# A change to a kernel

A Trainium2 kernel in Tile for eight cores. Each change is traced through the code before it is run; then its result is given, and at the end why.

## The inputs

From the reference program:

~~~python
kernel_name = 'mk_adaln_d1_jaxref_r4_e1a56e'
~~~

The reference program's inputs, by name, type and shape, before any split over the cores:

~~~text
L0_attn_x: bfloat16 [4, 2048, 256]
L0_attn_w_qkv: bfloat16 [256, 768]
L0_attn_w_proj: bfloat16 [256, 256]
L0_attn_b_proj: bfloat16 [256]
L0_ffn_gate_w: bfloat16 [8, 256]
L0_ffn_w_gate: bfloat16 [8, 256, 352]
L0_ffn_w_up: bfloat16 [8, 256, 352]
L0_ffn_w_down: bfloat16 [8, 352, 256]
L0_ffn_sw_gate: bfloat16 [256, 704]
L0_ffn_sw_up: bfloat16 [256, 704]
L0_ffn_sw_down: bfloat16 [704, 256]
L0_c: bfloat16 [4, 256]
L0_wmod: bfloat16 [256, 1536]
~~~

## The kernel

This version passes the check below. Parts that the changes do not touch are left out, as marked.

~~~python
import numpy as np
import concourse.bass as bass
import concourse.tile as tile
from concourse import mybir
BF = mybir.dt.bfloat16
F32 = mybir.dt.float32
I32 = mybir.dt.int32
A = mybir.ActivationFunctionType
OP = mybir.AluOpType
AX = mybir.AxisListType
S, D, H, HD = 2048, 256, 16, 16
E, F, FS = 8, 352, 704
NF = 28
EF = E * F
EPS = 1e-5
def input_shard_spec():
    b = ("core_a", "core_b")
    return {"L0_attn_x": (b, None, None), "L0_c": (b, None)}
def _tables():
    import ml_dtypes
    bf = ml_dtypes.bfloat16
    inv = 1.0 / 10000.0 ** (np.arange(0, HD, 2, dtype=np.float32) / HD)
    p = np.arange(128)
    ropek = np.zeros((2, 128, 16, 3, 8), np.float32)
    ropeq = np.zeros((2, 128, 8, 3, 8), np.float32)
    mask = np.zeros((2, 128, 64), np.float32)
    nmask = np.zeros((2, 128, 2, 2, 128), np.float32)
    for c in range(2):
        for b in range(16):
            own = p < 64
            pos = 128 * b + 2 * (p % 64) + np.where(own, c, 1 - c)
            a = pos[:, None].astype(np.float32) * inv[None]
            ropek[c, :, b, 0], ropek[c, :, b, 1], ropek[c, :, b, 2] = np.cos(a), np.sin(a), -np.sin(a)
        for i in range(8):
            a = (256 * i + 2 * p + c)[:, None].astype(np.float32) * inv[None]
            ropeq[c, :, i, 0], ropeq[c, :, i, 1], ropeq[c, :, i, 2] = np.cos(a), np.sin(a), -np.sin(a)
        kpos = 2 * (p % 64) + np.where(p < 64, c, 1 - c)
        qpos = 2 * np.arange(64) + c
        mask[c] = (kpos[:, None] <= qpos[None, :]).astype(np.float32)
    ropeq *= 0.25
    ident = np.eye(128, dtype=np.float32)
    tri = np.zeros((128, 8, 8), np.float32)
    for e in range(8):
        tri[:, e, :e] = 1.0
    return dict(
        ropek=ropek.reshape(2, 128, -1),
        ropeq=ropeq.reshape(2, 128, -1),
        mask=mask.astype(bf),
        identb=ident.astype(bf),
        identf=ident,
        tri=tri.reshape(128, 64),
    )
def kernel(tc, ins, outs):
    nc = tc.nc
    out = outs[0]
# ... lines 56 to 68 stand in the diff
                pending.pop(0)()
        def work(shape, dt=F32, name="work"):
            drain(2)
            return ps.tile(shape, dt, name=name, tag="work", bufs=3)
        identb = con.tile([128, 128], BF, name="identb")
        identf = con.tile([128, 128], F32, name="identf")
        xo = con.tile([128, 8, D], BF, name="xo")
        xt = con.tile([128, 8, D], BF, name="xt")
        xv = x[:, :, :].rearrange("o (i p two) d -> two p (o i) d", p=128, two=2)
        other = 1 - par
        def load_x(G):
            nc.sync.dma_start(out=xo[:, 2 * G:2 * G + 2, :], in_=xv[bass.ds(par, 1), :, 2 * G:2 * G + 2, :].squeeze(0))
            nc.sync.dma_start(out=xt[:, 2 * G:2 * G + 2, :], in_=xv[bass.ds(other, 1), :, 2 * G:2 * G + 2, :].squeeze(0))
        cT = con.tile([128, 2], BF, name="cT")
        wmod = con.tile([128, 2, 6 * D], BF, name="wmod", tag="wm")
        wmv = wmod_d[:, :].rearrange("(k p) n -> p k n", p=128)
        wqkv = con.tile([128, 2, 768], BF, name="wqkv")
        ropek = con.tile([128, 16, 3, 8], F32, name="ropek")
        ropeq = con.tile([128, 8, 3, 8], F32, name="ropeq")
        mask = con.tile([128, 64], BF, name="mask")
        wproj = con.tile([128, 2, D], BF, name="wproj")
        bproj = con.tile([128, D], BF, name="bproj")
        gatew = con.tile([8, D], BF, name="gatew")
        tri = con.tile([128, 8, 8], F32, name="tri")
        wg = con.tile([128, 2, NF * 128], BF, name="wg")
        wu = con.tile([128, 2, NF * 128], BF, name="wu")
        wd = con.tile([128, NF, D], BF, name="wd")
        mhalf = con.tile([128, 4], F32, name="mhalf")
        th = con.tile([128, 2], F32, name="th")
        sc = con.tile([128, 2], BF, name="sc")
        modv = con.tile([128, 8], F32, name="modv")
        def load_early():
            load_x(0)
            with nc.allow_non_contiguous_dma(reason="256 elements"):
                nc.scalar.dma_start(out=cT[:], in_=cvec[0, :].rearrange("(k p) -> p k", p=128))
            nc.scalar.dma_start(out=wmod[:, :, 0:512], in_=wmv[:, :, 0:512])
            nc.scalar.dma_start(out=identb[:], in_=T["identb"][:, :])
            nc.sync.dma_start(out=wqkv[:], in_=ins["L0_attn_w_qkv"][:, :].rearrange("(k p) n -> p k n", p=128))
            nc.sync.dma_start(out=ropek[:].rearrange("p a b c -> p (a b c)"), in_=T["ropek"][bass.ds(par, 1), :, :].squeeze(0))
            nc.sync.dma_start(out=ropeq[:].rearrange("p a b c -> p (a b c)"), in_=T["ropeq"][bass.ds(par, 1), :, :].squeeze(0))
            nc.sync.dma_start(out=mask[:], in_=T["mask"][bass.ds(par, 1), :, :].squeeze(0))
            load_x(1)
            nc.sync.dma_start(out=wmod[:, :, 512:], in_=wmv[:, :, 512:])
            for G in range(2, 4):
                load_x(G)
            nc.sync.dma_start(out=identf[:], in_=T["identf"][:, :])
            nc.sync.dma_start(out=wproj[:], in_=ins["L0_attn_w_proj"][:, :].rearrange("(k p) n -> p k n", p=128))
            nc.sync.dma_start(out=bproj[:], in_=ins["L0_attn_b_proj"][:].unsqueeze(0).to_broadcast([128, D]))
            nc.sync.dma_start(out=gatew[:], in_=ins["L0_ffn_gate_w"][:, :])
            nc.sync.dma_start(out=tri[:].rearrange("p a b -> p (a b)"), in_=T["tri"][:, :])
            for w, en, sn in ((wg, "L0_ffn_w_gate", "L0_ffn_sw_gate"), (wu, "L0_ffn_w_up", "L0_ffn_sw_up")):
                nc.sync.dma_start(out=w[:, :, EF:EF + FS], in_=ins[sn][:, :].rearrange("(k p) f -> p k f", p=128))
                for k in range(2):
                    nc.sync.dma_start(
                        out=w[:, k, 0:EF].rearrange("p (e f) -> p e f", e=E),
# ... lines 124 to 130 left out
        def mod_cols(dst, blocks):
            pm = work([128, 512], name="pm")
            for n, blk in enumerate(blocks):
                for k in range(2):
                    nc.tensor.matmul(pm[:, n:n + 1], lhsT=wmod[:, k, blk * 128:(blk + 1) * 128], rhs=sc[:, k:k + 1],
                                     start=(n == 0 and k == 0), stop=(k == 1), skip_group_check=True)
            nc.vector.tensor_copy(modv[:, dst:dst + 2], pm[:, 0:2])
            nc.vector.tensor_scalar_add(modv[:, dst + 2:dst + 4], pm[:, 2:4], 1.0)
        def mod_first():
            nc.scalar.activation(th[:], cT[:], A.Tanh, scale=0.5)
            nc.vector.tensor_scalar(out=th[:], in0=th[:], scalar1=0.5, scalar2=0.5, op0=OP.mult, op1=OP.add)
            nc.vector.tensor_tensor(out=sc[:], in0=th[:], in1=cT[:], op=OP.mult)
# ... lines 143 to 145 left out
        KT = con.tile([128, 4, S], BF, name="KT")
        QT = con.tile([128, 4, 1024], BF, name="QT")
# ... lines 148 to 154 left out
        gab = con.tile([128, 2, D], F32, name="gab")
        bg = con.tile([128, D], F32, name="bg")
        gT = con.tile([128, 2, 8], F32, name="gT")
        def setup2():
            mod_cols(4, (6, 7, 8, 9))
            yield 250
            pg = work([128, 2, D], name="pg")
            for k in range(2):
                for n, blk in enumerate((2, 5)):
                    nc.tensor.matmul(pg[:, n, :], lhsT=sc[:, k:k + 1].to_broadcast([128, 128]), rhs=wmod[:, k, blk * D:(blk + 1) * D],
                                     start=(n == 0 and k == 0), stop=(k == 1), skip_group_check=True)
            sgn = wk.tile([128, 2, D], F32, name="sgn", tag="f2k", bufs=3)
            mag = wk.tile([128, 2, D], F32, name="mag", tag="f2k", bufs=3)
            nc.vector.tensor_scalar(out=sgn[:], in0=pg[:], scalar1=0.0, scalar2=2.0, op0=OP.is_ge, op1=OP.mult)
            nc.vector.tensor_scalar_mul(mag[:], pg[:], -1.0)
            nc.vector.tensor_tensor(out=mag[:], in0=mag[:], in1=pg[:], op=OP.max)
            yield 500
            nc.vector.tensor_scalar_max(mag[:], mag[:], 0.25)
            nc.vector.scalar_tensor_tensor(out=gab[:], in0=sgn[:], scalar=-1.0, in1=mag[:], op0=OP.add, op1=OP.mult)
            nc.vector.tensor_scalar_mul(gab[:, 1, :], gab[:, 1, :], 0.5)
            yield 260
            for k in range(2):
                nc.gpsimd.tensor_tensor(out=wproj[:, k, :], in0=wproj[:, k, :], in1=gab[:, 0, :], op=OP.mult)
            yield 260
            nc.gpsimd.tensor_tensor(out=bg[:], in0=bproj[:], in1=gab[:, 0, :], op=OP.mult)
            yield 260
            pgt = work([128, 2, 8], BF, name="pgt")
            for k in range(2):
                nc.tensor.transpose(pgt[:, k, :], gatew[:, k * 128:(k + 1) * 128], identb[0:8, 0:8])
            nc.vector.tensor_copy(gT[:], pgt[:])
            yield 100
        def ln_stats(tiles, tag):
            n = len(tiles)
            mv = wk.tile([128, n, 2], F32, name=f"mv_{tag}")
            for j, t in enumerate(tiles):
                s6 = wk.tile([128, 6], F32, name=f"s6_{tag}", bufs=4)
                nc.vector.bn_stats(s6[:], t)
                nc.vector.bn_aggr(mv[:, j, :], s6[:])
            rs = wk.tile([128, n], F32, name=f"rs_{tag}")
            nc.vector.tensor_scalar_add(rs[:], mv[:, :, 1], EPS)
            nc.gpsimd.tensor_tensor(out=rs[:], in0=rs[:], in1=mhalf[:, 0:n], op=OP.pow)
            return mv, rs
        def prep(G):
            act = G < 2
            srcs = [xo[:, 2 * G, :], xo[:, 2 * G + 1, :], xt[:, 2 * G, :], xt[:, 2 * G + 1, :]]
            if G == 0:
                mod_first()
            mv, rs = ln_stats(srcs, "a")
            xn = wk.tile([128, 4, D], BF, name="xn")
            yield 0
            for j in range(4):
                nc.vector.tensor_scalar(out=xn[:, j, :], in0=srcs[j], scalar1=mv[:, j, 0:1], scalar2=rs[:, j:j + 1], op0=OP.subtract, op1=OP.mult)
            yield 0
            hT = wk.tile([128, 2, 4, 128], BF, name="hT", bufs=1)
            for k in range(2):
                pt = work([128, 4, 128], BF, name="pt")
                for j in range(4):
                    nc.tensor.transpose(pt[:, j, :], xn[:, j, k * 128:(k + 1) * 128], identb[:])
                for par_ in range(2):
                    o_ = hT[:, k, :, par_ * 64:(par_ + 1) * 64]
                    i_ = pt[:, 2 * par_:2 * par_ + 2, :].rearrange("p i (a r) -> p (i a) r", a=2)
                    if par_ and act:
                        nc.scalar.activation(o_, i_, A.Identity, scale=modv[:, 2 + k:3 + k], bias=modv[:, k:k + 1])
                    else:
                        nc.vector.tensor_scalar(out=o_, in0=i_, scalar1=modv[:, 2 + k:3 + k], scalar2=modv[:, k:k + 1], op0=OP.mult, op1=OP.add)
                yield 300
            hTo = wk.tile([128, 2, 256], BF, name="hTo", bufs=1)
# ... lines 222 to 228 stand in the diff
                t1 = wk.tile([128, H, 2, 8], BF, name="t1")
                t2 = wk.tile([128, H, 2, 8], BF, name="t2")
                nc.vector.tensor_tensor(out=t1[:].rearrange("p h t d -> p (h t) d"), in0=src.rearrange("p h t d -> p (h t) d"),
                                        in1=tab[:, 0:1, :].to_broadcast([128, 2 * H, 8]), op=OP.mult)
                nc.vector.tensor_tensor(out=t2[:, :, 0, :], in0=src[:, :, 1, :], in1=tab[:, 2:3, :].to_broadcast([128, H, 8]), op=OP.mult)
                nc.vector.tensor_tensor(out=t2[:, :, 1, :], in0=src[:, :, 0, :], in1=tab[:, 1:2, :].to_broadcast([128, H, 8]), op=OP.mult)
                (nc.gpsimd if G == 0 else nc.vector).tensor_tensor(out=dst, in0=t1[:].rearrange("p h t d -> p h (t d)"), in1=t2[:].rearrange("p h t d -> p h (t d)"), op=OP.add)
            for b in range(4):
                pk = work([128, 512], name="pk")
                for k in range(2):
                    nc.tensor.matmul(pk[:], lhsT=hT[:, k, b, :], rhs=wqkv[:, k, 256:768], start=(k == 0), stop=(k == 1))
                rope(kpad[G % 2][:, b, :, 0:16], pk[:, 0:256], ropek[:, 4 * G + b, :, :])
                if act:
                    nc.scalar.copy(V[G][:, b, :, 0:16], pk[:, 256:512].rearrange("p (h d) -> p h d", h=H))
                else:
                    nc.vector.tensor_copy(V[G][:, b, :, 0:16], pk[:, 256:512].rearrange("p (h d) -> p h d", h=H))
                yield 430
            for t in range(2):
                pq = work([128, 256], name="pq")
                for k in range(2):
                    nc.tensor.matmul(pq[:], lhsT=hTo[:, k, t * 128:(t + 1) * 128], rhs=wqkv[:, k, 0:256], start=(k == 0), stop=(k == 1))
                rope(qpad[G % 2][:, t, :, 0:16], pq[:], ropeq[:, 2 * G + t, :, :])
                yield 220
            for b2 in range(2):
                pt = work([128, 4, 256], BF, name="ptk")
                for g in range(4):
                    for b in range(2):
                        nc.tensor.transpose(pt[:, g, b * 128:(b + 1) * 128], kpad[G % 2][:, 2 * b2 + b, 4 * g:4 * g + 4, :].rearrange("p h d -> p (h d)"), identb[:])
                d_ = KT[:, :, G * 512 + b2 * 256:G * 512 + (b2 + 1) * 256]
                if act and b2:
                    nc.scalar.copy(d_, pt[:])
                else:
                    nc.vector.tensor_copy(d_, pt[:])
                yield 430
            pt = work([128, 4, 256], BF, name="ptq")
            for g in range(4):
# ... lines 265 to 271 stand in the diff
                env = {}
# ... lines 273 to 279 stand in the diff
                    if "av" not in env:
# ... lines 281 to 314 stand in the diff
                        mul_mask(P, 64, 4)
                        mul_mask(P, 256, 4)
# ... lines 317 to 331 stand in the diff
                        mul_mask(P, 64, 8)
# ... lines 333 to 450 stand in the diff
                e = r // F
                r2 = min((e + 1) * F, (f + 1) * 128)
                if r - f * 128 == 32:
# ... lines 454 to 574 stand in the diff
                    return next(q[0])
                except StopIteration:
                    q.pop(0)
            return None
        def slot(n_prep=1):
            for it in list(later):
                it[0] -= 1
                if it[0] <= 0:
# ... lines 583 to 588 stand in the diff
                if c is None:
# ... lines 590 to 599 stand in the diff
            nc.gpsimd.memset(mhalf[:], -0.5)
            pads(0)
            nc.gpsimd.memset(V[0][:, :, :, 16:17], 1.0)
            for t in pd1:
                nc.gpsimd.memset(t[:, :, 0:64], 0.0)
            run(prep(0))
            for t in pd2:
                nc.gpsimd.memset(t[:, :, 0:64], 0.0)
            pads(1)
            for G in range(1, 4):
                nc.gpsimd.memset(V[G][:, :, :, 16:17], 1.0)
            waiting = []
            preps.append(prep(1))
            bulk.append(setup2())
# ... lines 614 to 623 stand in the diff
                    for j in range(4):
                        ex(j)
# ... lines 626 to 632 stand in the diff
                            av()
                            sp()
                    waiting.append((done, fix is not None))
# ... lines 636 to 644 stand in the diff
                next(rest)
                for _ in range(2):
                    pull(bulk)
            while bulk:
                drain()
                pull(bulk)
                pull(bulk)
# ... lines 652 to 655 stand in the diff
~~~

## The check

Each version is built for the chip and then run in the instruction-level simulator with its race detector on. The run must end, and the outputs must be finite and agree with the reference within bounds. A version can fail by a data race, a semaphore race, a deadlock, NaN or inf, wrong values, a read of memory that it has not written, or a refusal by the build. The simulator fills memory that was never written with NaN and refuses most reads of bytes that still belong to an earlier tile. Tile gives a tile its slot at its first write; tiles of one tag take their slots in the order in which the code first writes them, while other ready work may be reordered; a deadlock over slots is found when the kernel is built. The race detector takes semaphore waits and drains, with what follows from them, as order. Queue order serves between TensorE's matmuls and transposes, except in the row-tile case below; on another engine it does not order a compute instruction's write after an earlier compute instruction's read, whatever the distance. It also counts as data races, when nothing orders them, two engines on one PSUM bank and 32-partition quadrant, reads included; two matmuls from different row tiles of one tiling mode into one bank and quadrant; and two Pool instructions in which different Q7 cores both read or both write the same 16 partitions, the cores being counted from each operand's start partition. A wait on an engine's compute instruction covers its earlier compute instructions. Most reads of SBUF or PSUM bytes last written under another tensor's name are refused, padding included.

## Change 1, to the kernel above

~~~diff
--- before.py
+++ after.py
@@ -56,13 +56,14 @@
     T = {k: nc.inline_tensor(v, name=f"tbl_{k}") for k, v in _tables().items()}
     x, cvec, wmod_d = ins["L0_attn_x"], ins["L0_c"], ins["L0_wmod"]
     par = nc.sync.partition_id() % 2
-    cdram = nc.dram_tensor("cdram", [4, 8, 256], BF)
+    cdram = nc.dram_tensor("cdram", [5, 8, 256], BF)
     from contextlib import ExitStack
     with ExitStack() as st:
         con = st.enter_context(tc.sbuf_pool(name="con", bufs=1))
         wk = st.enter_context(tc.sbuf_pool(name="wk", bufs=2))
         ppool = st.enter_context(tc.sbuf_pool(name="pp", bufs=3))
         ps = st.enter_context(tc.psum_pool(name="ps", bufs=1))
+        GROUPS = [(0, 1), (2, 3), (4, 5), (6,), (7,)]
         pending = []
         def drain(keep=0):
             while len(pending) > keep:
@@ -222,7 +223,7 @@
             nc.vector.tensor_copy(hTo[:].rearrange("p k (b r) -> p k b r", r=64), hT[:, :, :, 0:64])
             def rope(dst, ps_, tab):
                 if act:
-                    raw = wk.tile([128, 256], BF, name="raw", bufs=2)
+                    raw = wk.tile([128, 256], BF, name="raw", bufs=3)
                     nc.scalar.copy(raw[:], ps_)
                     ps_ = raw[:]
                 src = ps_.rearrange("p (h t d) -> p h t d", h=H, t=2)
@@ -265,7 +266,11 @@
                 for t in range(2):
                     nc.tensor.transpose(pt[:, g, t * 128:(t + 1) * 128], qpad[G % 2][:, t, 4 * g:4 * g + 4, :].rearrange("p h d -> p (h d)"), identb[:])
             nc.vector.tensor_copy(QT[:, :, G * 256:(G + 1) * 256], pt[:])
-        def units(G):
+        def units(grp):
+            tiles = GROUPS[grp]
+            G = tiles[0] // 2
+            nt = len(tiles)
+            Q0 = tiles[0] * 128
             O = wk.tile([128, 2, D], BF, name="O")
             res = []
             def pair(gp):
@@ -273,7 +278,7 @@
                 def score(s, g, c0, blk, q0, n):
                     for j in range(4):
                         nc.tensor.matmul(s[j][:, c0:c0 + n], lhsT=KT[32 * j:32 * j + 32, g, blk * 128:(blk + 1) * 128],
-                                         rhs=QT[32 * j:32 * j + 32, g, G * 256 + q0:G * 256 + q0 + n], start=True, stop=True, skip_group_check=True)
+                                         rhs=QT[32 * j:32 * j + 32, g, q0:q0 + n], start=True, stop=True, skip_group_check=True)
                 def banks():
                     return [ps.tile([128, 512], F32, name="s", tag="s", bufs=4) for _ in range(4)]
                 def av_blocks(P, g, specs):
@@ -281,34 +286,36 @@
                         env["av"] = ps.tile([128, 2, 8, 17], F32, name="av", tag="av", bufs=1)
                         env["first"] = True
                     for j in range(4):
-                        for c0, blk, tiles in specs:
-                            for n, t in enumerate(tiles):
+                        for c0, blk, ts in specs:
+                            for n, t in enumerate(ts):
                                 nc.tensor.matmul(env["av"][:, t, 4 * (g % 2) + j, :], lhsT=P[:, j, c0 + n * 128:c0 + (n + 1) * 128],
                                                  rhs=V[blk // 4][:, blk % 4, 4 * g + j, :],
                                                  start=env["first"], stop=False, skip_group_check=True)
                                 env["first"] = False
-                def full(g, u):
+                def full(parts):
                     d = {}
+                    n = nt * 128
                     def qk():
                         d["s"] = banks()
-                        for n in range(2):
-                            score(d["s"], g, n * 256, 2 * u + n, 0, 256)
-                        d["P"] = P = ppool.tile([128, 4, 512], BF, name="P")
+                        for i, (g, blk) in enumerate(parts):
+                            score(d["s"], g, i * n, blk, Q0, n)
+                        d["P"] = ppool.tile([128, 4, 512], BF, name="P")
                     def ex(j):
                         nc.scalar.activation(d["P"][:, j, :], d["s"][j][:], A.Exp)
                     def av():
-                        av_blocks(d["P"], g, [(0, 2 * u, (0, 1)), (256, 2 * u + 1, (0, 1))])
+                        for g in sorted(set(g for g, _ in parts)):
+                            av_blocks(d["P"], g, [(i * n, blk, range(nt)) for i, (g_, blk) in enumerate(parts) if g_ == g])
                     return qk, ex, None, av
                 def mul_mask(P, c0, n):
-                    (nc.vector if G == 0 else nc.gpsimd).tensor_tensor(out=P[:, 0:n, c0:c0 + 64], in0=P[:, 0:n, c0:c0 + 64],
-                                            in1=mask[:].unsqueeze(1).to_broadcast([128, n, 64]), op=OP.mult)
+                    (nc.vector if G == 0 else nc.gpsimd).tensor_tensor(
+                        out=P[:, 0:n, c0:c0 + 64], in0=P[:, 0:n, c0:c0 + 64], in1=mask[:].unsqueeze(1).to_broadcast([128, n, 64]), op=OP.mult)
                 def diag1(g):
                     P = pd1[g % 2]
                     d = {}
                     def qk():
                         d["s"] = s = banks()
-                        score(s, g, 0, 4 * G + 1, 64, 192)
-                        score(s, g, 192, 4 * G, 0, 256)
+                        score(s, g, 0, 4 * G + 1, Q0 + 64, 192)
+                        score(s, g, 192, 4 * G, Q0, 256)
                     def ex(j):
                         nc.scalar.activation(P[:, j, 64:512], d["s"][j][:, 0:448], A.Exp)
                     def fix():
@@ -317,15 +324,16 @@
                     def av():
                         av_blocks(P, g, [(0, 4 * G + 1, (0, 1)), (256, 4 * G, (0, 1))])
                     return qk, ex, fix, av
-                def diag2():
+                def diag2(ti, t):
                     P = pd2[gp]
                     d = {}
                     Pv = P[:].rearrange("p (g j) c -> p j g c", g=2)
+                    A_ = 2 * ti
                     def qk():
                         d["s"] = s = banks()
                         for g in (0, 1):
-                            score(s, 2 * gp + g, 256 * g, 4 * G + 3, 192, 64)
-                            score(s, 2 * gp + g, 256 * g + 64, 4 * G + 2, 128, 128)
+                            score(s, 2 * gp + g, 256 * g, A_ + 1, ti * 128 + 64, 64)
+                            score(s, 2 * gp + g, 256 * g + 64, A_, ti * 128, 128)
                     def ex(j):
                         nc.scalar.activation(Pv[:, j, :, 64:256], d["s"][j][:].rearrange("p (g c) -> p g c", g=2)[:, :, 0:192], A.Exp)
                     def fix():
@@ -333,118 +341,135 @@
                         mul_mask(P, 128, 8)
                     def av():
                         for g in (0, 1):
-                            av_blocks(P[:, 4 * g:4 * g + 4, :], 2 * gp + g, [(0, 4 * G + 3, (1,)), (128, 4 * G + 2, (1,))])
+                            av_blocks(P[:, 4 * g:4 * g + 4, :], 2 * gp + g, [(0, A_ + 1, (t,)), (128, A_, (t,))])
                         a_ = env["av"]
                         rec = wk.tile([128, 2, 8, 1], F32, name="rec")
-                        nc.vector.reciprocal(rec[:], a_[:, :, :, 16:17])
-                        nc.vector.tensor_tensor(out=O[:, :, 128 * gp:128 * gp + 128].rearrange("p t (h d) -> p t h d", h=8),
-                                                in0=a_[:, :, :, 0:16], in1=rec[:].to_broadcast([128, 2, 8, 16]), op=OP.mult)
+                        nc.vector.reciprocal(rec[:, 0:nt], a_[:, 0:nt, :, 16:17])
+                        nc.vector.tensor_tensor(out=O[:, 0:nt, 128 * gp:128 * gp + 128].rearrange("p t (h d) -> p t h d", h=8),
+                                                in0=a_[:, 0:nt, :, 0:16], in1=rec[:, 0:nt].to_broadcast([128, nt, 8, 16]), op=OP.mult)
                     return qk, ex, fix, av
-                for g in (2 * gp, 2 * gp + 1):
-                    for u in range(2 * G):
-                        res.append(full(g, u))
-                res.append(diag1(2 * gp))
-                res.append(diag1(2 * gp + 1))
-                res.append(diag2())
+                g0, g1 = 2 * gp, 2 * gp + 1
+                if nt == 2:
+                    for g in (g0, g1):
+                        for u in range(2 * G):
+                            res.append(full([(g, 2 * u), (g, 2 * u + 1)]))
+                    res.append(diag1(g0))
+                    res.append(diag1(g1))
+                    res.append(diag2(tiles[1], 1))
+                else:
+                    nb = 2 * tiles[0]
+                    for g in (g0, g1):
+                        for u in range(nb // 4):
+                            res.append(full([(g, 4 * u + i) for i in range(4)]))
+                    if nb % 4:
+                        res.append(full([(g, nb - 2 + i) for g in (g0, g1) for i in range(2)]))
+                    res.append(diag2(tiles[0], 0))
             pair(0)
             pair(1)
             return O, res
         sink = {}
-        def post(G, O):
-            last = G == 3
+        def post(grp, O):
+            tiles = GROUPS[grp]
+            nt = len(tiles)
+            N = nt * 128
+            last = grp == len(GROUPS) - 1
             OT = wk.tile([128, 2, 256], BF, name="OT")
             pt = work([128, 2, 256], BF, name="po")
             for k in range(2):
-                for t in range(2):
+                for t in range(nt):
                     nc.tensor.transpose(pt[:, k, t * 128:(t + 1) * 128], O[:, t, k * 128:(k + 1) * 128], identb[:])
-            nc.vector.tensor_copy(OT[:], pt[:])
+            nc.vector.tensor_copy(OT[:, :, 0:N], pt[:, :, 0:N])
             xb = wk.tile([128, 2, D], F32, name="xb", bufs=1)
-            for t in range(2):
-                nc.gpsimd.tensor_tensor(out=xb[:, t, :], in0=xo[:, 2 * G + t, :], in1=bg[:], op=OP.add)
+            for t in range(nt):
+                nc.gpsimd.tensor_tensor(out=xb[:, t, :], in0=xo[:, tiles[t], :], in1=bg[:], op=OP.add)
             yield 250
             pp_ = work([128, 2, 256], name="pp")
-            for t in range(2):
+            for t in range(nt):
                 for k in range(2):
                     nc.tensor.matmul(pp_[:, t, :], lhsT=OT[:, k, t * 128:(t + 1) * 128], rhs=wproj[:, k, :], start=(t == 0 and k == 0), stop=(k == 1), skip_group_check=True)
             x1 = wk.tile([128, 2, D], F32, name="x1")
-            nc.vector.tensor_tensor(out=x1[:], in0=pp_[:], in1=xb[:], op=OP.add)
-            mv, rs = ln_stats([x1[:, 0, :], x1[:, 1, :]], "b")
+            nc.vector.tensor_tensor(out=x1[:, 0:nt], in0=pp_[:, 0:nt], in1=xb[:, 0:nt], op=OP.add)
+            mv, rs = ln_stats([x1[:, t, :] for t in range(nt)], f"b{nt}")
             yield 430
             xn = wk.tile([128, 2, D], F32, name="xn2", tag="f2k", bufs=3)
-            for t in range(2):
+            for t in range(nt):
                 nc.vector.tensor_scalar(out=xn[:, t, :], in0=x1[:, t, :], scalar1=mv[:, t, 0:1], scalar2=rs[:, t:t + 1], op0=OP.subtract, op1=OP.mult)
             yield 0
             pt = work([128, 2, 256], name="px")
             for k in range(2):
-                for t in range(2):
+                for t in range(nt):
                     nc.tensor.transpose(pt[:, k, t * 128:(t + 1) * 128], xn[:, t, k * 128:(k + 1) * 128], identf[:])
             h32 = wk.tile([128, 2, 256], F32, name="h32", tag="f2k", bufs=3)
             hb = wk.tile([128, 2, 256], BF, name="hb")
             for k in range(2):
-                nc.vector.tensor_scalar(out=h32[:, k, :], in0=pt[:, k, :], scalar1=modv[:, 6 + k:7 + k], scalar2=modv[:, 4 + k:5 + k], op0=OP.mult, op1=OP.add)
+                nc.vector.tensor_scalar(out=h32[:, k, 0:N], in0=pt[:, k, 0:N], scalar1=modv[:, 6 + k:7 + k], scalar2=modv[:, 4 + k:5 + k], op0=OP.mult, op1=OP.add)
             if last:
-                nc.vector.tensor_copy(hb[:], h32[:])
+                nc.vector.tensor_copy(hb[:, :, 0:N], h32[:, :, 0:N])
             else:
-                nc.gpsimd.tensor_copy(hb[:], h32[:])
-            sink[G] = d = dict(x1=x1, hb=hb)
+                nc.gpsimd.tensor_copy(hb[:, :, 0:N], h32[:, :, 0:N])
+            sink[grp] = d = dict(x1=x1, hb=hb)
             yield 430
             pl = work([128, 2, 8], name="pl")
-            for t in range(2):
+            for t in range(nt):
                 for k in range(2):
                     nc.tensor.matmul(pl[:, t, :], lhsT=h32[:, k, t * 128:(t + 1) * 128], rhs=gT[:, k, :], start=(t == 0 and k == 0), stop=(k == 1), skip_group_check=True)
-            mx = wk.tile([128, 2], F32, name="mx")
-            nc.vector.tensor_reduce(out=mx[:], in_=pl[:], axis=AX.X, op=OP.max)
-            lg = wk.tile([128, 2, 8], F32, name="lg")
-            nc.vector.tensor_tensor(out=lg[:], in0=pl[:], in1=mx[:].unsqueeze(2).to_broadcast([128, 2, 8]), op=OP.subtract)
+            mx = wk.tile([128, 2], F32, name="mx")[:, 0:nt]
+            nc.vector.tensor_reduce(out=mx, in_=pl[:, 0:nt], axis=AX.X, op=OP.max)
+            lg = wk.tile([128, 2, 8], F32, name="lg")[:, 0:nt]
+            nc.vector.tensor_tensor(out=lg, in0=pl[:, 0:nt], in1=mx.unsqueeze(2).to_broadcast([128, nt, 8]), op=OP.subtract)
             yield 100
-            nc.scalar.activation(lg[:], lg[:], A.Exp)
-            sm = wk.tile([128, 2], F32, name="sm")
-            nc.vector.tensor_reduce(out=sm[:], in_=lg[:], axis=AX.X, op=OP.add)
-            nc.vector.reciprocal(sm[:], sm[:])
-            pr = wk.tile([128, 2, 8], F32, name="pr")
-            nc.vector.tensor_tensor(out=pr[:], in0=lg[:], in1=sm[:].unsqueeze(2).to_broadcast([128, 2, 8]), op=OP.mult)
-            cnt = wk.tile([128, 2, 8], F32, name="cnt")
-            gt = wk.tile([128, 2, 8, 8], F32, name="gt", bufs=1)
-            eq = wk.tile([128, 2, 8, 8], F32, name="eq", bufs=1)
-            oth = pr[:].unsqueeze(2).to_broadcast([128, 2, 8, 8])
-            me = pr[:].unsqueeze(3).to_broadcast([128, 2, 8, 8])
-            nc.vector.tensor_tensor(out=gt[:], in0=oth, in1=me, op=OP.is_gt)
-            nc.vector.tensor_tensor(out=eq[:], in0=oth, in1=me, op=OP.is_equal)
-            nc.vector.tensor_tensor(out=eq[:], in0=eq[:], in1=tri[:].unsqueeze(1).to_broadcast([128, 2, 8, 8]), op=OP.mult)
-            nc.vector.tensor_tensor(out=gt[:], in0=gt[:], in1=eq[:], op=OP.add)
-            nc.vector.tensor_reduce(out=cnt[:], in_=gt[:], axis=AX.X, op=OP.add)
+            nc.scalar.activation(lg, lg, A.Exp)
+            sm = wk.tile([128, 2], F32, name="sm")[:, 0:nt]
+            nc.vector.tensor_reduce(out=sm, in_=lg, axis=AX.X, op=OP.add)
+            nc.vector.reciprocal(sm, sm)
+            pr = wk.tile([128, 2, 8], F32, name="pr")[:, 0:nt]
+            nc.vector.tensor_tensor(out=pr, in0=lg, in1=sm.unsqueeze(2).to_broadcast([128, nt, 8]), op=OP.mult)
+            cnt = wk.tile([128, 2, 8], F32, name="cnt")[:, 0:nt]
+            gt = wk.tile([128, 2, 8, 8], F32, name="gt", bufs=1)[:, 0:nt]
+            eq = wk.tile([128, 2, 8, 8], F32, name="eq", bufs=1)[:, 0:nt]
+            oth = pr.unsqueeze(2).to_broadcast([128, nt, 8, 8])
+            me = pr.unsqueeze(3).to_broadcast([128, nt, 8, 8])
+            nc.vector.tensor_tensor(out=gt, in0=oth, in1=me, op=OP.is_gt)
+            nc.vector.tensor_tensor(out=eq, in0=oth, in1=me, op=OP.is_equal)
+            nc.vector.tensor_tensor(out=eq, in0=eq, in1=tri[:].unsqueeze(1).to_broadcast([128, nt, 8, 8]), op=OP.mult)
+            nc.vector.tensor_tensor(out=gt, in0=gt, in1=eq, op=OP.add)
+            nc.vector.tensor_reduce(out=cnt, in_=gt, axis=AX.X, op=OP.add)
             yield 0
             cw = wk.tile([128, 2, 8], F32, name="cw")
-            nc.vector.scalar_tensor_tensor(out=cw[:], in0=cnt[:], scalar=1.5, in1=pr[:], op0=OP.is_lt, op1=OP.mult)
-            nc.vector.tensor_reduce(out=sm[:], in_=cw[:], axis=AX.X, op=OP.add)
-            nc.vector.tensor_scalar(out=sm[:], in0=sm[:], scalar1=1e-20, scalar2=0.4, op0=OP.add, op1=OP.mult)
-            nc.vector.reciprocal(sm[:], sm[:])
-            nc.vector.tensor_tensor(out=cw[:], in0=cw[:], in1=sm[:].unsqueeze(2).to_broadcast([128, 2, 8]), op=OP.mult)
+            nc.vector.scalar_tensor_tensor(out=cw[:, 0:nt], in0=cnt, scalar=1.5, in1=pr, op0=OP.is_lt, op1=OP.mult)
+            nc.vector.tensor_reduce(out=sm, in_=cw[:, 0:nt], axis=AX.X, op=OP.add)
+            nc.vector.tensor_scalar(out=sm, in0=sm, scalar1=1e-20, scalar2=0.4, op0=OP.add, op1=OP.mult)
+            nc.vector.reciprocal(sm, sm)
+            nc.vector.tensor_tensor(out=cw[:, 0:nt], in0=cw[:, 0:nt], in1=sm.unsqueeze(2).to_broadcast([128, nt, 8]), op=OP.mult)
             yield 0
             pc = work([8, 256], name="pc")
-            for t in range(2):
+            for t in range(nt):
                 nc.tensor.transpose(pc[:, t * 128:(t + 1) * 128], cw[:, t, :], identf[:])
             cb = wk.tile([8, 256], BF, name="cb")
-            nc.vector.tensor_copy(cb[:], pc[:])
+            nc.vector.tensor_copy(cb[:, 0:N], pc[:, 0:N])
             yield 150
             Cb = wk.tile([128, E, 256], BF, name="Cb", bufs=1)
             if last:
-                for e2 in range(4):
-                    pb = work([128, 2, 256], name="pb")
-                    for i in range(2):
-                        e = 2 * e2 + i
-                        nc.tensor.matmul(pb[:, i, :], lhsT=identb[0:8, e:e + 1].to_broadcast([8, 128]), rhs=cb[:], start=(i == 0), stop=True, skip_group_check=True)
-                    nc.scalar.copy(Cb[:, 2 * e2:2 * e2 + 2, :], pb[:])
+                for e4 in range(2):
+                    pb = work([128, 4, 128], name="pb")
+                    for i in range(4):
+                        e = 4 * e4 + i
+                        nc.tensor.matmul(pb[:, i, :], lhsT=identb[0:8, e:e + 1].to_broadcast([8, 128]), rhs=cb[:, 0:N], start=(i == 0), stop=True, skip_group_check=True)
+                    nc.scalar.copy(Cb[:, 4 * e4:4 * e4 + 4, 0:N], pb[:])
                     yield 220
             else:
-                nc.sync.dma_start(out=cdram[G, :, :], in_=cb[:])
-                nc.sync.dma_start(out=Cb[:], in_=cdram[G, :, :].unsqueeze(0).to_broadcast([128, E, 256]))
+                nc.sync.dma_start(out=cdram[grp, :, 0:N], in_=cb[:, 0:N])
+                nc.sync.dma_start(out=Cb[:, :, 0:N], in_=cdram[grp, :, 0:N].unsqueeze(0).to_broadcast([128, E, N]))
             d["Cb"] = Cb
             if not last:
-                bulk.append(ffn(G))
+                bulk.append(ffn(grp))
         hF = con.tile([128, NF, 256], BF, name="hF")
         hs = con.tile([128, E, 2, 256], BF, name="hs")
         FORD = list(range(22, 28)) + list(range(22))
+        def batches(nt):
+            if nt == 2:
+                return [(f,) for f in FORD]
+            return [(22, 23), (24, 25), (26,), (27,)] + [(f, f + 1) for f in range(0, 22, 2)]
         def segs(f):
             r = f * 128
             while r < (f + 1) * 128:
@@ -454,121 +479,118 @@
                     r2 = min(r2, r + 32)
                 yield e, r - f * 128, r2 - f * 128
                 r = r2
-        def gu_mm(gu, f, hb):
-            n = 64 if f == 27 else 128
-            for k in range(2):
-                nc.tensor.matmul(gu[0:n, 0, :], lhsT=wg[:, k, f * 128:f * 128 + n], rhs=hb[:, k, :], start=(k == 0), stop=(k == 1), skip_group_check=True)
-            for e, a0, a1 in (segs(f) if f < 22 else [(None, 0, n)]):
+        def gu_mm(gu, fs, N, hb):
+            first = True
+            for i, f in enumerate(fs):
+                n = 64 if f == 27 else 128
+                c = slice(i * N, (i + 1) * N)
                 for k in range(2):
-                    nc.tensor.matmul(gu[a0:a1, 1, :], lhsT=wu[:, k, f * 128 + a0:f * 128 + a1], rhs=hb[:, k, :] if e is None else hs[:, e, k, :],
-                                     start=False, stop=(k == 1), skip_group_check=True)
-        def gu_act(gu, f, copy_u=False):
-            n = 64 if f == 27 else 128
+                    nc.tensor.matmul(gu[0:n, 0, c], lhsT=wg[:, k, f * 128:f * 128 + n], rhs=hb[:, k, 0:N], start=first, stop=(k == 1), skip_group_check=True)
+                    first = False
+                for e, a0, a1 in (segs(f) if f < 22 else [(None, 0, n)]):
+                    for k in range(2):
+                        nc.tensor.matmul(gu[a0:a1, 1, c], lhsT=wu[:, k, f * 128 + a0:f * 128 + a1], rhs=hb[:, k, 0:N] if e is None else hs[:, e, k, 0:N],
+                                         start=False, stop=(k == 1), skip_group_check=True)
+        def gu_act(gu, fs, N, copy_u=False):
+            n = 64 if fs[0] == 27 else 128
+            W = N * len(fs)
             tt = wk.tile([128, 256], BF, name="tt", bufs=3)
-            nc.scalar.activation(tt[0:n, :], gu[0:n, 0, :], A.Tanh, scale=0.5)
-            u = gu[0:n, 1, :]
+            nc.scalar.activation(tt[0:n, 0:W], gu[0:n, 0, 0:W], A.Tanh, scale=0.5)
+            u = gu[0:n, 1, 0:W]
             if copy_u:
-                uc = wk.tile([128, 256], BF, name="uc", bufs=3)
-                nc.scalar.copy(uc[0:n, :], u)
-                u = uc[0:n, :]
+                uc = wk.tile([128, 256], BF, name="uc", tag="raw", bufs=3)
+                nc.scalar.copy(uc[0:n, 0:W], u)
+                u = uc[0:n, 0:W]
             aa = wk.tile([128, 256], BF, name="aa", bufs=3)
-            nc.vector.scalar_tensor_tensor(out=aa[0:n, :], in0=tt[0:n, :], scalar=1.0, in1=gu[0:n, 0, :], op0=OP.add, op1=OP.mult)
-            nc.vector.tensor_tensor(out=hF[0:n, f, :], in0=aa[0:n, :], in1=u, op=OP.mult)
+            nc.vector.scalar_tensor_tensor(out=aa[0:n, 0:W], in0=tt[0:n, 0:W], scalar=1.0, in1=gu[0:n, 0, 0:W], op0=OP.add, op1=OP.mult)
+            m = len(fs)
+            nc.vector.tensor_tensor(out=hF[0:n, fs[0]:fs[0] + m, 0:N], in0=aa[0:n, 0:W].rearrange("p (m n) -> p m n", m=m),
+                                    in1=u.rearrange("p (m n) -> p m n", m=m), op=OP.mult)
         def down(y, f, t, first, stop):
             n = 64 if f == 27 else 128
             nc.tensor.matmul(y, lhsT=hF[0:n, f, t * 128:(t + 1) * 128], rhs=wd[0:n, f, :], start=first, stop=stop, skip_group_check=True)
-        def scale_h(e, hb, Cb, eng):
-            eng.tensor_tensor(out=hs[:, e, :, :], in0=hb[:], in1=Cb[:, e:e + 1, :].to_broadcast([128, 2, 256]), op=OP.mult)
+        def scale_h(e, N, hb, Cb, eng):
+            eng.tensor_tensor(out=hs[:, e, :, 0:N], in0=hb[:, :, 0:N], in1=Cb[:, e:e + 1, 0:N].to_broadcast([128, 2, N]), op=OP.mult)
+        def finish_o(o, y, x1, t, eng):
+            yg = wk.tile([128, D], F32, name="yg")
+            nc.vector.tensor_tensor(out=yg[:], in0=y[:], in1=gab[:, 1, :], op=OP.mult)
+            eng.tensor_tensor(out=o[:, t, :], in0=yg[:], in1=x1[:, t, :], op=OP.add)
         later = []
-        def ffn(G):
-            d = sink[G]
+        def ffn(grp):
+            nt = len(GROUPS[grp])
+            N = nt * 128
+            d = sink[grp]
             x1, hb, Cb = d["x1"], d["hb"], d["Cb"]
-            for i, f in enumerate(FORD):
-                if i < 8:
-                    scale_h(i, hb, Cb, nc.gpsimd)
+            e = 0
+            for i, fs in enumerate(batches(nt)):
+                while e < min(8, (i + 1) * (3 - nt)):
+                    scale_h(e, N, hb, Cb, nc.gpsimd)
+                    e += 1
                 gu = work([128, 2, 256], name="gu")
-                gu_mm(gu, f, hb)
-                pending.append(lambda gu=gu, f=f: gu_act(gu, f))
+                gu_mm(gu, fs, N, hb)
+                pending.append(lambda gu=gu, fs=fs: gu_act(gu, fs, N))
                 yield 430
             yield None
             drain()
             o = wk.tile([128, 2, D], BF, name="o")
-            for t in range(2):
+            for t in range(nt):
                 y = work([128, 256], name="y")
                 for i, f in enumerate(FORD):
                     down(y[:], f, t, i == 0, i == NF - 1)
                     if i % 4 == 3:
                         yield 430
-                yg = wk.tile([128, D], F32, name="yg")
-                nc.vector.tensor_tensor(out=yg[:], in0=y[:], in1=gab[:, 1, :], op=OP.mult)
-                nc.gpsimd.tensor_tensor(out=o[:, t, :], in0=yg[:], in1=x1[:, t, :], op=OP.add)
-            later.append([3, lambda: send(G, o)])
+                finish_o(o, y, x1, t, nc.gpsimd)
+            later.append([3, lambda: send(grp, o)])
         every = con.tile([128, 8, 2, D], BF, name="every", tag="wm")
         ov = out[:, :, :].rearrange("b (i p two) d -> p b two i d", p=128, two=2)
-        def send(G, o):
-            ev = every
-            with tc.collective(replica_groups=[list(range(8))], shared_outs=[ev[:]], sems=1) as cc:
+        def send(grp, o):
+            tiles = GROUPS[grp]
+            nt = len(tiles)
+            last = grp == len(GROUPS) - 1
+            ev = every[:, :, 0:nt, :].rearrange("p r t d -> p r (t d)") if nt == 2 else wk.tile([128, E, 256], BF, name="Cb", bufs=1)[:] if last else every[:, :, 0, :]
+            with tc.collective(replica_groups=[list(range(8))], shared_outs=[ev], sems=1) as cc:
                 (recv,) = cc.sems
-                cc.remote_dma_broadcast_einops(ev[:].rearrange("p r t d -> p r (t d)"), o[:].rearrange("p t d -> p (t d)"), remote_sem=recv, repeat="R p f -> S p R f")
-                cc.wait_inc(recv, 16, acquire=[ev[:]])
+                cc.remote_dma_broadcast_einops(ev, o[:, 0:nt, :].rearrange("p t d -> p (t d)"), remote_sem=recv, repeat="R p f -> S p R f")
+                cc.wait_inc(recv, 16, acquire=[ev])
             for r in range(8):
-                nc.sync.dma_start(out=ov[:, r // 2, r % 2, 2 * G:2 * G + 2, :], in_=ev[:, r, :, :])
-        def ffn_last(G, rest):
-            def gtile():
-                return ps.tile([128, 2, 256], F32, name="gul", tag="s", bufs=4)
-            def step():
-                try:
-                    next(rest)
-                except StopIteration:
-                    pass
-            d = sink[G]
+                (nc.scalar if last and r % 2 else nc.sync).dma_start(
+                    out=ov[:, r // 2, r % 2, tiles[0]:tiles[0] + nt, :], in_=ev[:, r, :].rearrange("p (t d) -> p t d", t=nt))
+        def ffn_last(grp, rest):
+            N = 128
+            d = sink[grp]
             x1, hb = d["x1"], d["hb"]
             o = wk.tile([128, 2, D], BF, name="o")
             y = None
             lag = []
-            def finish_o(t):
-                yg = wk.tile([128, D], F32, name="yg")
-                nc.vector.tensor_tensor(out=yg[:], in0=y[t][:], in1=gab[:, 1, :], op=OP.mult)
-                nc.vector.tensor_tensor(out=o[:, t, :], in0=yg[:], in1=x1[:, t, :], op=OP.add)
-            for i, f in enumerate(FORD):
-                if i < 6:
-                    step()
-                    step()
-                if i == 6:
+            for i, fs in enumerate(batches(1)):
+                if i < 4:
+                    next(rest, None)
+                    next(rest, None)
+                if i == 4:
                     for _ in rest:
                         pass
                     for e in range(8):
-                        scale_h(e, hb, d["Cb"], nc.vector)
-                gu = gtile()
-                gu_mm(gu, f, hb)
-                gu_act(gu, f, True)
-                lag.append(f)
-                if i == 8:
-                    y = [work([128, 256], name="y") for t in range(2)]
+                        scale_h(e, N, hb, d["Cb"], nc.vector if e < 3 or e % 2 else nc.gpsimd)
+                gu = ps.tile([128, 2, 256], F32, name="gul", tag="s", bufs=4)
+                gu_mm(gu, fs, N, hb)
+                gu_act(gu, fs, N, True)
+                lag.append(fs)
+                if i == 6:
+                    y = work([128, 256], name="y")
                 while y is not None and len(lag) > 3:
-                    f0 = lag.pop(0)
-                    down(y[0][:], f0, 0, f0 == FORD[0], False)
-            for f0 in lag:
-                down(y[0][:], f0, 0, False, f0 == FORD[-1])
-            finish_o(0)
-            send_half(0, o, every[:, :, 0, :])
-            for i, f in enumerate(FORD):
-                down(y[1][:], f, 1, i == 0, i == NF - 1)
-            finish_o(1)
-            send_half(1, o, wk.tile([128, E, 256], BF, name="Cb", bufs=1)[:])
-        def send_half(t, o, ev):
-            with tc.collective(replica_groups=[list(range(8))], shared_outs=[ev], sems=1) as cc:
-                (recv,) = cc.sems
-                cc.remote_dma_broadcast_einops(ev, o[:, t, :], remote_sem=recv, repeat="R p f -> S p R f")
-                cc.wait_inc(recv, 16, acquire=[ev])
-            for r in range(8):
-                (nc.sync if r % 2 else nc.scalar).dma_start(out=ov[:, r // 2, r % 2, 6 + t, :], in_=ev[:, r, :])
+                    for f0 in lag.pop(0):
+                        down(y[:], f0, 0, f0 == FORD[0], False)
+            for fs in lag:
+                for f0 in fs:
+                    down(y[:], f0, 0, False, f0 == FORD[-1])
+            finish_o(o, y, x1, 0, nc.vector)
+            send(grp, o)
         def run(gen):
             for _ in gen:
                 pass
         preps, posts, bulk = [], [], []
         credit = [0.0]
-        SLOT = 1250
+        SLOT = 1400
         def pull(q):
             while q:
                 try:
@@ -583,6 +605,10 @@
                     later.remove(it)
                     it[1]()
             credit[0] = min(credit[0] + SLOT, 1.5 * SLOT)
+            for q in (preps,) * n_prep + (posts,):
+                c = pull(q)
+                if c is not None:
+                    credit[0] -= c
             n = 0
             while credit[0] > 0 and n < 4 and len(pending) < 2:
                 c = pull(bulk)
@@ -590,10 +616,6 @@
                     break
                 credit[0] -= c
                 n += 1
-            for q in (preps,) * n_prep + (posts,):
-                c = pull(q)
-                if c is not None:
-                    credit[0] -= c
         ET = mybir.EngineType
         with tc.manual_schedule(engines={ET.PE, ET.Activation, ET.DVE, ET.Pool}):
             load_early()
@@ -614,10 +636,10 @@
             def flush(keep):
                 while len(waiting) > keep:
                     waiting.pop(0)[0]()
-            for G in range(4):
-                O, us = units(G)
-                def start_post(G=G, O=O):
-                    posts.append(post(G, O))
+            for grp in range(len(GROUPS)):
+                O, us = units(grp)
+                def start_post(grp=grp, O=O):
+                    posts.append(post(grp, O))
                 for i, (qk, ex, fix, av) in enumerate(us):
                     qk()
                     drain()
@@ -626,7 +648,7 @@
                     if fix:
                         fix()
                     flush(1 if waiting and waiting[-1][1] else 0)
-                    slot(2 if G == 0 else 1)
+                    slot(2 if grp == 0 else 1)
                     done = av
                     if i == len(us) - 1:
                         def done(av=av, sp=start_post):
@@ -636,9 +658,16 @@
                 while preps:
                     drain()
                     slot()
-                if G < 2:
-                    preps.append(prep(G + 2))
+                if grp < 2:
+                    preps.append(prep(grp + 2))
             flush(0)
+            while len(posts) > 1:
+                drain()
+                slot()
+            while len(bulk) > 1:
+                drain()
+                pull(bulk)
+                pull(bulk)
             rest = posts.pop(0)
             for _ in range(4):
                 drain()
@@ -652,4 +681,4 @@
             drain()
             for it in later:
                 it[1]()
-            ffn_last(3, rest)
+            ffn_last(len(GROUPS) - 1, rest)
~~~

### Trace

1. The hunks, in order.
 - `cdram` grows to five rows, and `GROUPS` splits the tiles into three pairs and two singles.
 - `raw` goes to bufs=3.
 - `units(grp)` gets absolute query offsets and a list-driven `full(parts)`. `diag2(ti, t)` is parametrised, and single tiles get a new unit list.
 - `post(grp)` slices everything by `nt` and `N`. The statistics tag becomes `b{nt}`, and the last `pb` packs four experts.
 - `batches`, `gu_mm`, `gu_act` and `scale_h` handle two f-blocks per bank when N=128, and `uc` moves to tag `raw`.
 - `send` covers three layouts, and `ffn_last` handles one tile.
 - `SLOT` becomes 1400, and preps and posts are pulled before bulk. The tail gains two loops.

2. Attention coverage. For tile 6, `nb` is 12, so 12//4 = 3 full units per g cover blocks 0..11, and `diag2(6, 0)` takes `A_`=12 and 13. For tile 7, `nb` is 14: three units per g, then one mixed unit with blocks 12 and 13 of both g, then blocks 14 and 15. In pairs, `ti`=2G+1 gives `A_`=4G+2, with queries at G*256+128 and G*256+192, the old values. In `full` units each bank gets 2×256 or 4×128 = 512 columns, so their `ex` reads only written columns. Row tile j still writes only bank `s[j]`. Closed.

3. The `av` bank. With nt=1 only t=0 is written. Does a reader touch t=1? `rec[:, 0:nt]` and `a_[:, 0:nt, ...]` do not. The mixed unit selects `g_ == g`, so c0 is 0,128 and then 256,384, with heads 4g+j. `env["first"]` starts the bank once, and later matmuls overwrite clear bits, as the Trainium skill's PSUM page states. Closed.

4. `gu` with two f-blocks. [128,2,256] F32 is exactly one bank. Only the first gate matmul has start, and a two-block batch has n=128, so it clears all four quadrants. The second f writes columns 128:256 with clear bits: k=0 overwrites, k=1 adds. The `segs` pieces stay in separate quadrants. For (27,), n=64 clears the two quadrants used. `hF[0:n, fs[0]:fs[0]+m, 0:N]` receives m×N values. The batches list 22..27 and 0..21 once each. Each DVE product has at most one PSUM input. Closed.

5. Scaled inputs. Singles emit two `scale_h` per batch, so all eight stand after i=3, and routed blocks begin at i=4. Pairs emit eight by i=7. Block f=0 at i=6 needs only expert 0. `ffn_last` emits all eight at i=4 before its `gu_mm`. Closed.

6. Does the two-deep `x1` tag deadlock, now that there are five groups? `post(grp)` writes `x1` on DVE, and its slot waits for `ffn(grp-2)`'s `finish_o`. Under `manual_schedule` that work must come earlier in the code, so the slots have to be counted. Units per group are 6, 14, 22, 14 and 16. A diag2's `av` is flushed in the second iteration of the next group, so a post is pulled from slot 2 and ends at slot 10. It writes `x1` in slot 3.

7. `ffn(0)` enters at group 1 slot 10. `len(pending) < 2` allows two `gu` per slot, giving 10 by slot 14. Group 2 slots 1 to 9 bring 28, with credit staying positive (lowest 380 after slot 5). Slot 10 meets `yield None`. Slots 11 to 15 take 4, 3, 3, 3 and 1 y-steps, and `ffn(0)` ends in slot 15. `post(2)` writes `x1` in group 3 slot 3, so this is safe.

8. `ffn(1)` makes 2 `gu` in that slot and 16 by slot 22. In group 3 it reaches 28 at slot 6 and None at slot 7. Its y-steps run 4, 4, 4, 2 in slots 8 to 11, and it ends in slot 11. `post(3)` writes `x1` in group 4 slot 3, six slots later. Closed by count.

9. The last group. `post(3)` ends at group 4 slot 10 and appends `ffn(3)`. `flush(0)` appends `post(4)`, and no slot runs after it while posts holds one entry. `while len(bulk) > 1` finishes `ffn(2)` before `next(rest)` writes `x1`. Four `next(rest)` calls reach the yield after `sink[grp] = d`, so `sink[4]` exists. Six yields remain, and `ffn_last` takes them at i=0..2. At i=4 `d["Cb"]` is set.

10. `Cb` has one slot. Is a later write placed before an earlier group's readers? `post(3)` writes at slot 10 of group 4. `ffn(2)` had 7 `gu` by the end of group 3, so its eighth `scale_h` falls in slot 1. `post(4)`'s ACT copies come in `ffn_last`, after `ffn(3)` is drained. `send(4)`'s tile follows the `scale_h` reads. The `o` tag holds too: `o(4)` follows the loop that sends everything in `later`.

11. `work` has three slots. Two pending `gu` plus a new tile make three, and `y` is created after `drain()`. Pulling preps first means fewer pending at their allocation. Closed.

12. Partial writes. `hb`, `h32`, `cb`, `Cb`, `hs`, `lg`, `pr` and `O` are written and read over the same `0:N` or `0:nt`. The `pb` tile is four 128-column blocks in one bank, all copied. `uc` writes `0:n, 0:W` before its read. `cdram` row 4 is never used. SBUF falls: `uc`'s three 512-byte slots go, `raw` gains one, and the `b1` statistics are tiny.

13. `send`. Pairs merge contiguous t and d. Group 3 uses `every[:, :, 0, :]` and group 4 a `Cb` tile, the two destinations the old halves used. Each is waited with `acquire=[ev]` before its output reads. `ov` at `tiles[0]` with nt rows matches `t=nt`. Every output tile 0..7 is sent once.

14. Weighing. The riskiest new access is the `x1` write of `post(3)`, and the count in step 8 closes it with `ffn(1)` done six slots before. For `post(4)` the line `while len(bulk) > 1:` closes it. What remains is how the collective takes the rearranged view in `shared_outs`, which the Trainium skill does not say. The forecast is a pass.

Verdict before the run: it passes the check (chance of passing: 85 in 100).

### Result

The version passed the check.

## Why change 1 passed

A near version deadlocked:

~~~text
concourse.bass_interp.DeadlockException: Deadlock detected!
Tile x1_4929 (needed by I-4930, InstTensorTensor from kernel.py::391) is waiting for a slot of tag 'x1' (without tag= or offset=, a tile's tag is its name) of pool 'wk' (bufs=2); all of that tag's slots are held by x1_3104, x1_4034.
Tile gu_4965 (needed by I-4966, InstMatmult from kernel.py::488) is waiting for a slot of tag 'work' of pool 'ps' (bufs=3); all of that tag's slots are held by gu_4947, pp_4926, y_4833.
If the tiles on a line above must be live at the same time, raise bufs= for their tag or give some of them another tag.
[cut]
~~~

From that version to this one:

~~~diff
--- before.py
+++ after.py
@@ -591,5 +591,5 @@
         preps, posts, bulk = [], [], []
         credit = [0.0]
-        SLOT = 1250
+        SLOT = 1400
         def pull(q):
             while q:
@@ -665,4 +665,8 @@
                 drain()
                 slot()
+            while len(bulk) > 1:
+                drain()
+                pull(bulk)
+                pull(bulk)
             rest = posts.pop(0)
             for _ in range(4):
~~~

The tightest place is `post(4)`'s write of `x1`, a tag with two slots. Under `manual_schedule` the code order holds on DVE, so `ffn(2)`'s last `finish_o` must be written before that `x1`.

The near version's message shows the opposite order. `x1_4929` is a single tile's, since only two ids (the two `k` matmuls) lie between it and `pp_4926`; by the count below it is `post(4)`'s, so both slots are held by the tiles of `post(2)` and `post(3)`. `y_4833` is `ffn(2)`'s: the DVE product `yg` of its `finish_o`, which the Pool read of `x1` needs, is queued behind the `x1` write. Recounting `slot()` at 1250, `ffn(2)` has made 11 of 14 y-steps when group 4 ends. The tail's second `next(rest)` then writes `pp_4926` and `x1_4929`, and only the pulls after it emit the `finish_o`, then `gu_4947` and `gu_4965`. That matches the message's ids: the 17 from 4930 to 4946 are the `x1` write, seven of `ln_stats`, four `down` matmuls, three of `finish_o` and two `scale_h`.

At `SLOT = 1400` the same count gives 28 `gu` by slot 11 of group 4, y-steps 4, 4, 4, 2 in slots 12 to 15, and the finish in slot 15. By that count (not run with either edit alone) the new value already suffices, and `while len(bulk) > 1:` finds one entry. The loop still guarantees the order whatever the credit. The deciding rule, two slots plus code order, comes from the code and the message.

On a chip. No chip run of this version is shown, and a pass in the simulator leaves that open.

The trace in hindsight. The forecast was right. Steps 6, 8 and 9 decided it: they name the `x1` tag, count its slots and place `ffn(2)` before `next(rest)`. The counts of steps 7, 8 and 10 recompute exactly, the low of 380 included.

Step 9 is false in "`while len(bulk) > 1` finishes `ffn(2)`": by the same credit count `ffn(2)` ends in slot 15 of group 4, so the loop finds only `ffn(3)`. Step 14's "For `post(4)` the line `while len(bulk) > 1:` closes it" holds as a guarantee, though at 1400 the credit closes it first and the loop is only a guard.

The result settles the doubt about the rearranged view in `shared_outs`.

To carry over. When a credit-driven schedule gains groups under a fixed engine order, count for each tag with two slots and one tile per group, the final tail included, whether the last reader of the tile two groups back is emitted before the new first write.
